# A change to a kernel

A Trainium2 kernel in raw Bass. Each change is traced through the code before it is run; then its result is given, and at the end why.

## The inputs

The reference program's inputs, by name, type and shape:

~~~text
L0_attn_query: float32 [8, 2048, 256]
L0_attn_Wq: float32 [256, 256]
L0_attn_bq: float32 [256]
L0_attn_Wk: float32 [256, 256]
L0_attn_bk: float32 [256]
L0_attn_Wv: float32 [256, 256]
L0_attn_bv: float32 [256]
L0_attn_Wo: float32 [256, 256]
L0_attn_bo: float32 [256]
L0_attn_temperature: float32 []
L0_attn_landmark_idx: int32 [64]
L0_ffn_We: float32 [8, 256, 256]
L0_ffn_be: float32 [8, 256]
L0_ffn_Wg: float32 [8, 256]
L0_ffn_bg: float32 [8]
~~~

## The kernel

This version passes the check below. Parts that the changes do not touch are left out, as marked.

~~~python
import concourse.bass as bass
from concourse import mybir
from contextlib import ExitStack
BATCH, SEQ, D, H, HD, NL, E = 8, 2048, 256, 16, 16, 64, 8
P = 128
T = BATCH * SEQ
CH = 512
CPB = SEQ // CH
NCH = T // CH
KC = D // P
HPS = H // KC
PAIRS = H // 2
TPC = CH // P
AHEAD = 3
REG = 1e-6
EPS = 1e-5
NORM_MIN = 1e-10
BIG = 3.0e38
GJ_PIECES = 4
GJ_POOL = 3
C_ID, C_HEAD, C_NEG, C_LO, C_M16, C_NSEL, C_IOTA, C_REG, C_EXP, C_BES, C_EPS, C_MINUS, C_END = (
    0, 128, 136, 200, 201, 217, 225, 233, 297, 301, 302, 306, 310)
def program(nc, xT, x, wq, wk, wv, wo, we, wg, bq, bk, bv, bo, be3, bg, temp, idx, gbase, consts, out):
    f32, f32r = mybir.dt.float32, mybir.dt.float32r
    i32, u32 = mybir.dt.int32, mybir.dt.uint32
    ALU, ACT = mybir.AluOpType, mybir.ActivationFunctionType
    w_dram = nc.dram_tensor("w_dram", [BATCH * H, NL, NL], f32).ap()
    winv_dram = nc.dram_tensor("winv_dram", [(BATCH + 1) * H, NL, NL], f32).ap()
    xT_v = xT.rearrange("(k p) t -> p k t", p=P)
    x_v = x.rearrange("(c t p) d -> c p t d", t=TPC, p=P)
    out_v = out.rearrange("(c t p) d -> c p t d", t=TPC, p=P)
    ctx = ExitStack()
    with ctx:
        def sb(name, shape, dt=f32):
            return ctx.enter_context(nc.sbuf_tensor(name, shape, dt))
        def sem(name):
            return ctx.enter_context(nc.semaphore(name))
        bank = [ctx.enter_context(nc.psum_tensor(f"bank{i}", [P, 512], f32)) for i in range(8)]
        cst = sb("cst", [P, C_END])
        ident = cst[:, C_ID:C_ID + P]
        neg_block = cst[:, C_NEG:C_NEG + 64].rearrange("p (s r) -> p s r", s=KC)
        lo_sign = cst[:, C_LO:C_LO + 1]
        neg_sel = cst[:, C_NSEL:C_NSEL + 8].rearrange("p (u i) -> p u i", u=2)
        bq_sb, bk_sb = sb("bq_sb", [P, KC]), sb("bk_sb", [P, KC])
        bv_sb, bo_sb = sb("bv_sb", [P, D]), sb("bo_sb", [P, D])
        bg_sb, temp_sb, invt = sb("bg_sb", [P, E]), sb("temp_sb", [P, 1]), sb("invt", [P, 1])
        phi_max, phi_min, tpos = sb("phi_max", [P, 1]), sb("phi_min", [P, 1]), sb("tpos", [P, 1])
        idx_sb, gbase_sb, rows_sb = sb("idx_sb", [P, 1], i32), sb("gbase_sb", [P, 4], i32), sb("rows_sb", [P, 4], i32)
        wh, wl = sb("wh", [P, 4, KC, D], f32r), sb("wl", [P, 4, KC, D], f32r)
        with nc.sbuf_tensor("inversion", [P, 2, NL * NL], f32) as inversion:
            g_all, t_all = inversion[:, 0], inversion[:, 1]
        g3 = g_all.rearrange("p (r c) -> p r c", r=NL)
        t3 = t_all.rearrange("p (r c) -> p r c", r=NL)
        w_raw = t_all[:, 0:2048].rearrange("p (w k n) -> p w k n", w=4, k=KC)
        wk_sb = [t_all[0:64, 2048 + 1024 * i:3072 + 1024 * i].rearrange("p (s h k) -> p s h k", s=KC, h=HPS)
                 for i in range(2)]
        weh, wel = sb("weh", [P, KC, E * D], f32r), sb("wel", [P, KC, E * D], f32r)
        wg_raw, wg_s = sb("wg_raw", [P, KC, E]), sb("wg_s", [P, KC, 2 * E], f32r)
        be_s = sb("be_s", [24, D], f32r)
        sel_q = sb("sel_q", [32, PAIRS, P], f32r)
        NB1 = BATCH + 1
        l2h, l2l = sb("l2h", [P, KC, NB1 * NL]), sb("l2l", [P, KC, NB1 * NL])
        nlt, nlt_cur = sb("nlt", [P, NB1, PAIRS]), sb("nlt_cur", [P, PAIRS])
        bdh, bdl = [sb("bdh0", [P, KC, HPS, NL], f32r)], [sb("bdl0", [P, KC, HPS, NL], f32r)]
        x_raw = [sb(f"x_raw{i}", [P, KC, CH]) for i in range(2)]
        xh = [sb(f"xh{i}", [P, KC, CH], f32r) for i in range(2)]
        xl = [sb(f"xl{i}", [P, KC, CH], f32r) for i in range(2)]
        kh, kl = [sb("kh0", [P, KC, CH], f32r)], [sb("kl0", [P, KC, CH], f32r)]
        sq = sb("sq", [P, KC, CH])
        augk = [sb("augk0", [64, CH], f32r)]
        aug_hi = sb("aug_hi", [32, CH], f32r)
        phi = sb("phi", [P, 8, CH])
        zt = sb("zt", [P, NB1, 4 * NL])
        attn_h, attn_l = sb("attn_h", [P, KC, CH], f32r), sb("attn_l", [P, KC, CH], f32r)
        lm_x = phi[:, 0:2, :].rearrange("p a (b d) -> p (a b) d", b=2)
        gj_f, gj_r, gj_p = sb("gj_f", [P, NL]), sb("gj_r", [P, NL]), sb("gj_p", [P, 1])
        zero_c, minus1 = sb("zero_c", [P, NL]), sb("minus1", [P, 1])
        st1, mv1, ve1, rs1, nm1 = (sb("st1", [P, TPC, 6]), sb("mv1", [P, TPC, 2]), sb("ve1", [P, TPC]),
                                   sb("rs1", [P, TPC]), sb("nm1", [P, TPC]))
        st2, mv2, ve2, rs2, nm2 = (sb("st2", [P, TPC, 6]), sb("mv2", [P, TPC, 2]), sb("ve2", [P, TPC]),
                                   sb("rs2", [P, TPC]), sb("nm2", [P, TPC]))
        nt1, nt2 = sb("nt1", [P, TPC]), sb("nt2", [P, TPC])
        lg0, lg, m8, i8 = (sb("lg0", [P, TPC, E]), sb("lg", [P, TPC, E]), sb("m8", [P, TPC, 8]),
                           sb("i8", [P, TPC, 8], u32))
        if2, gd, ge, gs, gw1, gw2 = (sb("if2", [P, TPC, 2]), sb("gd", [P, TPC]), sb("ge", [P, TPC]),
                                     sb("gs", [P, TPC]), sb("gw1", [P, TPC]), sb("gw2", [P, TPC]))
        oh1, oh2, gate, gate_h = (sb("oh1", [P, TPC, E]), sb("oh2", [P, TPC, E]),
                                  [sb(f"gate{i}", [P, TPC, E]) for i in range(2)],
                                  sb("gate_h", [P, TPC, E], f32r))
        g_st, g_t = sb("g_st", [P, TPC, 24]), sb("g_t", [24, CH], f32r)
        with ExitStack() as stage1:
            def sb1(name, shape, dt=f32):
                return stage1.enter_context(nc.sbuf_tensor(name, shape, dt))
# ... lines 94 to 143 left out
        gate_done, gate_read, gd_ready, ge_ready, gst_ready, gtr_done, gt_ready, be_done, be_added = (
            sem("gate_done"), sem("gate_read"), sem("gd_ready"), sem("ge_ready"), sem("gst_ready"),
            sem("gtr_done"), sem("gt_ready"), sem("be_done"), sem("be_added"))
        ffn_done, comb_done, part_ready, part_sum, acc_done, ln2_stats, ln2_coef, res_ready, res_stored = (
            sem("ffn_done"), sem("comb_done"), sem("part_ready"), sem("part_sum"), sem("acc_done"), sem("ln2_stats"), sem("ln2_coef"),
            sem("res_ready"), sem("res_stored"))
        block = ctx.enter_context(nc.Block())
        W_EXPS = 2 * BATCH
        def raw(ap):
            return ap.bitcast(f32)
        def rep(ap, axis, n):
            a = ap.unsqueeze(axis)
            shape = list(a.shape)
            shape[axis] = n
            return a.broadcast_to(shape)
        def in_batch(b, n=NL):
            return bass.ds(b * n, n)
        class Steps:
            def __init__(self, eng, semaphore):
                self.eng, self.sem, self.base, self.n = eng, semaphore, 0, 0
            def did(self, instruction):
                self.n += 1
                instruction.then_inc(self.sem, 1)
            def wait(self):
                self.eng.wait_ge(self.sem, self.base + self.n)
            def then(self, instruction):
                self.did(instruction)
                self.wait()
            def enter(self, i, per_turn):
                self.start = self.base + self.n
                self.per_turn, self.n = per_turn, 0
                self.base = self.start + i * per_turn
            def leave(self, turns):
                assert self.n == self.per_turn, (self.n, self.per_turn)
                self.base, self.n = self.start + turns * self.per_turn, 0
        def q_starts_batch(cc):
            return cc == CPB - 2
        def product3(outp, ah, al, bh, bl, first, last):
            nc.tensor.matmul(outp, ah, bh, start=first, stop=False)
            nc.tensor.matmul(outp, al, bh, start=False, stop=False)
            return nc.tensor.matmul(outp, ah, bl, start=False, stop=last)
# ... lines 185 to 268 left out
            def block_lo(b, at):
                for s in range(KC):
                    last = nc.gpsimd.tensor_tensor(
                        bdl[at][:, s], rep(l2l[:, s, in_batch(b)], 1, HPS),
                        rep(cst[:, C_HEAD:C_HEAD + HPS], 2, NL), ALU.mult)
                return last
# ... lines 275 to 286 left out
            def layernorm_coefs(mv, ve, rs, nt, nm, cols):
                own.then(nc.gpsimd.tensor_tensor(ve[:, cols], mv[:, cols, 1], cst[:, C_EPS:C_EPS + TPC][:, cols], ALU.add))
                own.then(nc.gpsimd.tensor_tensor(rs[:, cols], ve[:, cols], cst[:, C_EXP:C_EXP + TPC][:, cols], ALU.pow))
                own.then(nc.gpsimd.tensor_tensor(nt[:, cols], mv[:, cols, 0], rs[:, cols], ALU.mult))
                return nc.gpsimd.tensor_tensor(nm[:, cols], nt[:, cols], cst[:, C_MINUS:C_MINUS + TPC][:, cols], ALU.mult)
            def block_lo_q(b):
                for s in range(KC):
                    nc.gpsimd.tensor_tensor(bdl[0][:, s], rep(l2l[:, s, in_batch(b)], 1, HPS),
                                            rep(cst[:, C_HEAD:C_HEAD + HPS], 2, NL), ALU.mult).then_inc(qbdl_ready, 1)
            def split_lo(c, at):
                pool.wait_ge(xqh_ready, c + 1)
                nc.gpsimd.tensor_tensor(xl[at][:], x_raw[at][:], raw(xh[at][:]), ALU.subtract).then_inc(xql_ready, 1)
            def attn_lo(c, s):
                pool.wait_ge(attnh_ready, 2 * c + s + 1)
                nc.gpsimd.tensor_tensor(attn_l[:, s], attn[:, s], raw(attn_h[:, s]), ALU.subtract).then_inc(attnl_ready, 1)
            def residual(c):
                pool.wait_ge(xt_loaded, 16 * (c + 1))
                nc.gpsimd.tensor_tensor(x_tok[:], x_tok[:], rep(bo_sb[:], 1, TPC), ALU.add).then_inc(xb_ready, 1)
            def ln1(c):
                pool.wait_ge(ln1_stats, c + 1)
                layernorm_coefs(mv1, ve1, rs1, nt1, nm1, slice(0, TPC)).then_inc(ln1_coef, 1)
            def sum_parts(p, t):
                pool.wait_ge(part_ready, 8 * p + 2 * t + 3)
                own.then(nc.gpsimd.tensor_tensor(part[:, 0], part[:, 0], part[:, 1], ALU.add))
                nc.gpsimd.tensor_tensor(part[:, 0, 0:D], part[:, 0, 0:D], part[:, 0, D:2 * D], ALU.add).then_inc(part_sum, 1)
            def ln2(p, t):
                pool.wait_ge(ln2_stats, TPC * p + t + 1)
                layernorm_coefs(mv2, ve2, rs2, nt2, nm2, slice(t, t + 1)).then_inc(ln2_coef, 1)
# ... lines 315 to 351 left out
        def _(act):
            def split_hi(at, ready):
                nc.scalar.activation(xh[at][:], x_raw[at][:], ACT.Copy).then_inc(ready, 1)
# ... lines 355 to 378 left out
            def exps(c, t):
                for s in range(KC):
                    n = 2 * t + s
                    act.wait_ge(dist_done, W_EXPS + 8 * c + n + 1)
                    if s == 0:
                        act.wait_ge(z_done, TPC * c + t + 1)
                    nc.scalar.activation(phi[:, n], bank[6 + s][:], ACT.Exp, scale=invt[:]).then_inc(exp_done, 1)
            def keys(c, at):
                for s in range(KC):
                    act.wait_ge(kproj_done, 2 * (c + 1) + s + 1)
                    if s == 0:
                        act.wait_ge(norm_done, c + 1)
                    nc.scalar.activation(kh[at][:, s], bank[2 + s][:], ACT.Identity, bias=bk_sb[:, s:s + 1])
                    nc.scalar.activation(sq[:, s], bank[2 + s][:], ACT.Square, bias=bk_sb[:, s:s + 1]).then_inc(s_ready, 1)
# ... lines 393 to 403 left out
                    exps(c, 0)
                    act.wait_ge(dist_done, W_EXPS + 8 * c)
                    keys(c + 1, cc % 2)
                    exps(c, 1)
                    exps(c, 2)
                    exps(c, 3)
                    act.wait_ge(x_loaded[cc % 2], 16 * (2 * b + cc // 2 + 2))
                    act.wait_ge(vproj_done, 2 * (c + 1))
                    split_hi((cc + 1) % 2, xh_ready)
                    if cc == CPB - 1:
                        act.wait_ge(z_done, TPC * (c + 2))
                        nc.scalar.activation(zt[:, bass.ds(b, 1), :].rearrange("p a z -> p (a z)"),
                                             bank[5][:, 0:4 * NL], ACT.Copy).then_inc(zt_saved, 1)
            act.wait_ge(zt_saved, BATCH + 1)
            nc.scalar.activation(zt[:, BATCH, :], zt[:, 0, :], ACT.Copy).then_inc(zt_saved, 1)
            act.wait_ge(zt_saved, BATCH + 2)
            def z_of_batch(b):
                act.wait_ge(ztr_done, b)
                nc.scalar.activation(zt_cur[:], zt[:, bass.ds(b, 1), :].rearrange("p a z -> p (a z)"),
                                     ACT.Copy).then_inc(zt_cur_ready, 1)
            def norms_of_batch(b):
                nc.scalar.activation(nlt_cur[:], nlt[:, bass.ds(b, 1), :].rearrange("p a i -> p (a i)"),
                                     ACT.Copy).then_inc(nlt_ready, 1)
                act.wait_ge(nlt_ready, b + 1)
            def z_landmark_major(b):
                act.wait_ge(ztr_done, b + 1)
                act.wait_ge(y_done, b)
                nc.scalar.activation(zk[:], bank[5][0:64, :], ACT.Copy).then_inc(zk_ready, 1)
            def queries(c):
                for s in range(KC):
                    act.wait_ge(qproj_done, 2 * c + s + 1)
                    if s == 0:
                        act.wait_ge(qdist_done, PAIRS * c)
                        act.wait_ge(qnorm_done, c)
                    nc.scalar.activation(kh[0][:, s], bank[6 + s][:], ACT.Identity, bias=bq_sb[:, s:s + 1])
                    nc.scalar.activation(sq[:, s], bank[6 + s][:], ACT.Square, bias=bq_sb[:, s:s + 1]).then_inc(qs_ready, 1)
            def q_exps(c, pairs):
                for i in pairs:
                    act.wait_ge(qdist_done, PAIRS * c + i + 1)
                    if i % 4 == 0:
                        act.wait_ge(out_done, 2 * c)
                    nc.scalar.activation(phi[:, i], bank[6 + i % 2][:], ACT.Exp,
                                         bias=nlt_cur[:, i:i + 1], scale=invt[:]).then_inc(qexp_done, 1)
            def attn_hi(c, s):
                act.wait_ge(attn_ready, 2 * c + s + 1)
                act.wait_ge(wo_done, 2 * c)
                nc.scalar.activation(attn_h[:, s], attn[:, s], ACT.Copy).then_inc(attnh_ready, 1)
            def query_hi(c, at, turn):
                act.wait_ge(xq_loaded[at], 16 * (turn + 1))
                act.wait_ge(qproj_done, 2 * c - 2)
                split_hi(at, xqh_ready)
            def normalise_rows(c, at):
                act.wait_ge(ln1_coef, c + 1)
                for t in range(TPC):
                    nc.scalar.activation(x1[at][:, t], x1[at][:, t], ACT.Identity, bias=nm1[:, t:t + 1],
                                         scale=rs1[:, t:t + 1]).then_inc(x1_ready, 1)
            def x1_hi(c, at):
                for tp in range(2):
                    act.wait_ge(x1t_done, 2 * c + tp + 1)
                    nc.scalar.activation(x1h[at][:, :, tp * 256:tp * 256 + 256].rearrange("p k (t j) -> p t k j", t=2),
                                         bank[tp][:].rearrange("p (t k j) -> p t k j", t=2, k=KC),
                                         ACT.Copy).then_inc(x1h_ready, 1)
            def gate_exp(c):
                act.wait_ge(gd_ready, c + 1)
                nc.scalar.activation(ge[:], gd[:], ACT.Exp).then_inc(ge_ready, 1)
            def gates_T(c):
                act.wait_ge(gtr_done, c + 1)
                nc.scalar.activation(g_t[:], bank[1][0:24, :], ACT.Copy).then_inc(gt_ready, 1)
            def weigh(p, n, at):
                t, q = n // 4, n % 4
                act.wait_ge(ffn_done, 16 * p + n + 1)
                act.wait_ge(acc_done, TPC * p + t + 1)
                for u in range(2):
                    e = 2 * q + u
                    last = nc.scalar.activation(part[:, q // 2, u * D:(u + 1) * D], bank[3][:, u * D:(u + 1) * D],
                                                ACT.Copy, scale=gate[at][:, t, e:e + 1])
                last.then_inc(part_ready, 1)
            def result(p, t):
                act.wait_ge(ln2_coef, TPC * p + t + 1)
                if t == 0:
                    act.wait_ge(res_stored, 16 * (p + 1))
                nc.scalar.activation(y_out[:, t], acc[:, t % 2], ACT.Identity, bias=nm2[:, t:t + 1],
                                     scale=rs2[:, t:t + 1]).then_inc(res_ready, 1)
            act.wait_ge(vproj_done, 2 * (NCH + 1))
            for c in range(2):
                act.wait_ge(xq_loaded[c], 16)
                split_hi(c, xqh_ready)
            act.wait_ge(v_done, 2 * (NCH + 1))
            act.wait_ge(norm_done, NCH + 2)
            z_of_batch(0)
            norms_of_batch(0)
            queries(0)
            z_landmark_major(0)
            q_exps(0, range(PAIRS))
            act.wait_ge(winv_stored, 32)
            for i in range(2 * KC):
                act.wait_ge(we_loaded, 32 * KC)
                nc.scalar.activation(weh[:, i // 2, 1024 * (i % 2):1024 * (i % 2 + 1)], we_raw[i],
                                     ACT.Copy).then_inc(w_split_h, 1)
            attn_hi(0, 0)
            attn_hi(0, 1)
            queries(1)
            query_hi(2, 0, 1)
            q_exps(1, range(PAIRS))
            normalise_rows(0, 0)
            x1_hi(0, 0)
            gate_exp(0)
            attn_hi(1, 0)
            attn_hi(1, 1)
            queries(2)
            gates_T(0)
            with act.Fori(0, BATCH) as b:
                for cc in range(CPB):
                    p = b * CPB + cc
                    c, q = p + 1, p + 2
                    me, nxt = cc % 2, (cc + 1) % 2
                    if q_starts_batch(cc):
                        z_of_batch(b + 1)
                        act.wait_ge(qexp_done, PAIRS * (q + 1))
                        norms_of_batch(b + 1)
                    weigh(p, 1, me)
                    if q_starts_batch(cc):
                        z_landmark_major(b + 1)
                    q_exps(q, range(0, 2))
                    normalise_rows(c, nxt)
                    q_exps(q, range(2, 4))
                    weigh(p, 3, me)
                    x1_hi(c, nxt)
                    q_exps(q, range(4, 6))
                    query_hi(q + 1, nxt, 2 * b + (cc + 3) // 2)
                    q_exps(q, range(6, 8))
                    weigh(p, 5, me)
                    gate_exp(c)
                    weigh(p, 7, me)
                    attn_hi(q, 0)
                    result(p, 0)
                    queries(q + 1)
                    result(p, 1)
                    weigh(p, 9, me)
                    attn_hi(q, 1)
                    gates_T(c)
                    weigh(p, 11, me)
                    weigh(p, 13, me)
                    result(p, 2)
                    weigh(p, 15, me)
                    result(p, 3)
        @block.vector
        def _(dve):
            own = Steps(dve, dve_step)
            V = nc.vector
            V.memset(zero_c[:], 0.0)
            V.memset(raw(augk[0][:]), 1.0)
            V.memset(raw(augk[1][:]), 1.0)
            own.did(V.memset(minus1[:], -1.0))
            dve.wait_ge(small_loaded, 16 * 11)
            V.reciprocal(invt[:], temp_sb[:])
            own.then(V.tensor_scalar(tpos[:], temp_sb[:], 0.0, None, ALU.is_gt))
            own.then(V.tensor_scalar(phi_min[:], tpos[:], -1.0, 1.0, ALU.mult, ALU.add))
            V.scalar_tensor_tensor(phi_max[:], phi_min[:], BIG, tpos[:], ALU.mult, ALU.add)
            mask = cst[0:32, C_M16:C_M16 + H]
            V.tensor_copy(sel_q[:].rearrange("p i (u k) -> p i u k", u=2),
                          rep(mask.rearrange("p (i u) -> p i u", u=2), 3, NL))
            for i in range(2):
                last = V.tensor_copy(augm[i][0:32], rep(mask.rearrange("p (s h) -> p s h", s=KC), 3, NL))
            V.tensor_copy(be_tmp[:], be_raw[:])
            own.then(V.tensor_copy(wg_s[:, :, 0:E], wg_raw[:]))
            V.tensor_tensor(wg_s[:, :, E:2 * E], wg_raw[:], raw(wg_s[:, :, 0:E]), ALU.subtract)
            V.scalar_tensor_tensor(be_s[:], raw(be_tmp[:]), cst[0:24, C_BES:C_BES + 1], be_raw[:], ALU.mult,
                                   ALU.add).then_inc(setup_done, 1)
            dve.wait_ge(w_split_h, 1)
            V.tensor_tensor(wl[:], w_raw, raw(wh[:]), ALU.subtract).then_inc(w_split_l, 1)
            dve.wait_ge(xh_ready, 1)
            for k in range(KC):
                last = V.tensor_tensor(xl[0][:, k], bank[k][:], raw(xh[0][:, k]), ALU.subtract)
            last.then_inc(xl_ready, 1)
            def project_lo(dst, hi, src, bias, s):
                return V.scalar_tensor_tensor(dst[:, s], src[:], bias[:, s:s + 1], raw(hi[:, s]), ALU.add, ALU.subtract)
            def norm_rows(dst, src):
                own.then(V.tensor_copy(aug_hi[:], src[0:32, :]))
                return V.scalar_tensor_tensor(dst, raw(aug_hi[:]), lo_sign[0:32, :], src[0:32, :], ALU.mult, ALU.add)
            for s in range(KC):
                dve.wait_ge(s_ready, s + 1)
                project_lo(kl[0], kh[0], bank[2 + s], bk_sb, s).then_inc(kl_done, 1)
            dve.wait_ge(kl_done, 2)
            V.tensor_scalar(l2h[:, :, 0:BATCH * NL], raw(kh[0][:]), 2.0, None, ALU.mult)
            V.tensor_scalar(l2l[:, :, 0:BATCH * NL], raw(kl[0][:]), 2.0, None, ALU.mult)
            V.tensor_scalar(l2h[:, :, BATCH * NL:], raw(kh[0][:, :, 0:NL]), 2.0, None, ALU.mult)
            V.tensor_scalar(l2l[:, :, BATCH * NL:], raw(kl[0][:, :, 0:NL]), 2.0, None, ALU.mult).then_inc(l2_ready, 1)
            dve.wait_ge(norm_done, 1)
            norm_rows(augk[0][0:32, :], bank[4]).then_inc(aug_done, 1)
            dve.wait_ge(aug_done, 1)
            V.tensor_copy(ln_rows[32:64, 0:BATCH * NL], raw(augk[0][0:32, :]))
            own.then(V.tensor_copy(ln_rows[32:64, BATCH * NL:], raw(augk[0][0:32, 0:NL])))
            def block_hi(b, at, low):
                for s in range(KC):
                    V.tensor_tensor(bdh[at][:, s], rep(l2h[:, s, in_batch(b)], 1, HPS),
                                    rep(cst[:, C_HEAD:C_HEAD + HPS], 2, NL), ALU.mult)
                    if low:
                        V.tensor_tensor(bdl[at][:, s], rep(l2l[:, s, in_batch(b)], 1, HPS),
                                        rep(cst[:, C_HEAD:C_HEAD + HPS], 2, NL), ALU.mult)
                    last = V.tensor_tensor(augm[at][32:64, s], rep(ln_rows[32:64, in_batch(b)], 1, HPS),
                                           rep(cst[32:64, C_M16 + HPS * s:C_M16 + HPS * (s + 1)], 2, NL), ALU.mult)
                return last
            def kernel_matrix(b):
                for s in range(KC):
                    dve.wait_ge(exp_done, 2 * b + s + 1)
                    w = wk_sb[b % 2][:, s]
                    own.then(V.tensor_scalar(w, w, phi_max[0:64, :], phi_min[0:64, :], ALU.min, ALU.max))
                    V.tensor_tensor(w, w, rep(cst[0:64, C_REG:C_REG + NL], 1, HPS), ALU.add).then_inc(w_ready, 1)
# ... lines 613 to 620 left out
            def clamp(c, t):
                for s in range(KC):
                    n = 2 * t + s
                    dve.wait_ge(exp_done, W_EXPS + 8 * c + n + 1)
                    V.tensor_scalar(phi[:, n], phi[:, n], phi_max[:], phi_min[:], ALU.min, ALU.max).then_inc(phi_ready, 1)
            def keys_lo(c, at):
                for s in range(KC):
                    dve.wait_ge(s_ready, 2 * (c + 1) + s + 1)
                    project_lo(kl[at], kh[at], bank[2 + s], bk_sb, s).then_inc(kl_done, 1)
            def values(c, tp, at):
                dve.wait_ge(vproj_done, 2 * c + tp + 1)
                dve.wait_ge(z_done, TPC * c)
                V.tensor_tensor(v_aug[at][:, 2 * tp:2 * tp + 2, :, 0:HD],
                                bank[tp][:].rearrange("p (t h d) -> p t h d", t=2, h=H),
                                rep(bv_sb[:].rearrange("p (h d) -> p h d", h=H), 1, 2), ALU.add).then_inc(v_done, 1)
            def key_norms(c, at):
                dve.wait_ge(norm_done, c + 2)
                norm_rows(augk[at][0:32, :], bank[4]).then_inc(aug_done, 1)
            def split_lo(c, at):
                dve.wait_ge(xh_ready, c + 2)
                V.tensor_tensor(xl[at][:], x_raw[at][:], raw(xh[at][:]), ALU.subtract).then_inc(xl_ready, 1)
# ... lines 642 to 703 left out
            def queries_lo(c):
                for s in range(KC):
                    dve.wait_ge(qs_ready, 2 * c + s + 1)
                    project_lo(kl[0], kh[0], bank[6 + s], bq_sb, s).then_inc(ql_done, 1)
            def query_norms(c):
                dve.wait_ge(qnorm_done, c + 1)
                norm_rows(augk[0][0:32, :], bank[4]).then_inc(qaug_done, 1)
            def block_hi_q(b):
                for s in range(KC):
                    V.tensor_tensor(bdh[0][:, s], rep(l2h[:, s, in_batch(b)], 1, HPS),
                                    rep(cst[:, C_HEAD:C_HEAD + HPS], 2, NL), ALU.mult).then_inc(qbdh_ready, 1)
            def q_clamp(c, pairs):
                for i in pairs:
                    dve.wait_ge(qexp_done, PAIRS * (c + 1) + i + 1)
                    V.tensor_scalar(phi[:, i], phi[:, i], phi_max[:], phi_min[:], ALU.min, ALU.max).then_inc(qphi_ready, 1)
# ... lines 719 to 727 left out
            def norm_begin(c, s):
                dve.wait_ge(out_done, 2 * c + s + 1)
                dve.wait_ge(attn_ready, 2 * c + s)
                own.then(V.tensor_scalar(nrm[:], bank[5][:], NORM_MIN, None, ALU.max))
                own.did(V.reciprocal(nrm[:, 0:CH // 2], nrm[:, 0:CH // 2]))
            def norm_end(c, s):
                own.then(V.reciprocal(nrm[:, CH // 2:], nrm[:, CH // 2:]))
                if not isinstance(c, int):
                    dve.wait_ge(attnl_ready, 2 * c + s - 1)
                V.tensor_tensor(attn[:, s], bank[4][:], nrm[:], ALU.mult).then_inc(attn_ready, 1)
            def residual_stats(c, at):
                dve.wait_ge(xb_ready, c + 1)
                for t in range(TPC):
                    if t % 2 == 0:
                        dve.wait_ge(wo_done, 2 * c + t // 2 + 1)
                    V.tensor_tensor(x1[at][:, t], bank[t // 2][:, 256 * (t % 2):256 * (t % 2) + 256], x_tok[:, t],
                                    ALU.add).then_inc(h_done, 1)
                dve.wait_ge(h_done, TPC * (c + 2))
                for t in range(TPC):
                    step = V.bn_stats(st1[:, t], x1[at][:, t])
                own.then(step)
                dve.sem_inc(dve_waited, 1)
                for t in range(TPC):
                    step = V.bn_aggr(mv1[:, t], st1[:, t])
                step.then_inc(ln1_stats, 1)
            def x1_lo(c, at):
                for tp in range(2):
                    dve.wait_ge(x1h_ready, 2 * c + tp + 1)
                    V.tensor_tensor(x1l[at][:, :, tp * 256:tp * 256 + 256].rearrange("p k (t j) -> p t k j", t=2),
                                    bank[tp][:].rearrange("p (t k j) -> p t k j", t=2, k=KC),
                                    raw(x1h[at][:, :, tp * 256:tp * 256 + 256]).rearrange("p k (t j) -> p t k j", t=2),
                                    ALU.subtract).then_inc(x1l_ready, 1)
            def gates(p, at):
                dve.wait_ge(gate_done, p + 1)
                logit = bank[0][:, 0:TPC * 2 * E].rearrange("p (t e) -> p t e", t=TPC)
                own.then(V.tensor_tensor(lg0[:], logit[:, :, 0:E], rep(bg_sb[:], 1, TPC), ALU.add))
                V.tensor_tensor(lg[:], logit[:, :, E:2 * E], lg0[:], ALU.add).then_inc(gate_read, 1)
                dve.wait_ge(gate_read, p + 1)
                dve.sem_inc(dve_waited, 1)
                for t in range(TPC):
                    step = V.max(m8[:, t], lg[:, t])
                own.then(step)
                V.tensor_tensor(gd[:], m8[:, :, 1], m8[:, :, 0], ALU.subtract).then_inc(gd_ready, 1)
                for t in range(TPC):
                    step = V.max_index(i8[:, t], m8[:, t], lg[:, t])
                own.then(step)
                own.then(V.tensor_copy(if2[:], i8[:, :, 0:2]))
                iota = rep(cst[:, C_IOTA:C_IOTA + E], 1, TPC)
                V.tensor_tensor(oh1[:], iota, rep(if2[:, :, 0], 2, E), ALU.is_equal)
                V.tensor_tensor(oh2[:], iota, rep(if2[:, :, 1], 2, E), ALU.is_equal)
                dve.wait_ge(ge_ready, p + 1)
                own.then(V.tensor_scalar(gs[:], ge[:], 1.0, None, ALU.add))
                own.then(V.reciprocal(gw1[:], gs[:]))
                own.then(V.tensor_tensor(gw2[:], gw1[:], ge[:], ALU.mult))
                V.tensor_tensor(oh1[:], oh1[:], rep(gw1[:], 2, E), ALU.mult)
                own.then(V.tensor_tensor(oh2[:], oh2[:], rep(gw2[:], 2, E), ALU.mult))
                own.then(V.tensor_tensor(gate[at][:], oh1[:], oh2[:], ALU.add))
                own.then(V.tensor_copy(gate_h[:], gate[at][:]))
                V.tensor_copy(g_st[:, :, 0:E], raw(gate_h[:]))
                V.tensor_tensor(g_st[:, :, E:2 * E], gate[at][:], raw(gate_h[:]), ALU.subtract)
                V.tensor_copy(g_st[:, :, 2 * E:3 * E], raw(gate_h[:])).then_inc(gst_ready, 1)
                dve.wait_ge(gst_ready, p + 1)
            def add_bias(p, at):
                for t in range(TPC):
                    if t % 2 == 0:
                        dve.wait_ge(be_done, 2 * p + t // 2 + 1)
                    step = V.tensor_tensor(x1[at][:, t], bank[t // 2][:, 256 * (t % 2):256 * (t % 2) + 256],
                                           x1[at][:, t], ALU.add)
                step.then_inc(be_added, 1)
            def combine(p, n, at):
                t, q = n // 4, n % 4
                k = 8 * p + n // 2
                dve.wait_ge(ffn_done, 16 * p + n + 1)
                if q == 0:
                    dve.wait_ge(be_added, p + 1)
                    dve.wait_ge(res_ready, TPC * p + t + 3)
                else:
                    dve.wait_ge(comb_done, k + 1)
                a = acc[:, t % 2]
                own.then(V.scalar_tensor_tensor(a, bank[2][:, 0:D], gate[at][:, t, 2 * q:2 * q + 1],
                                                x1[at][:, t] if q == 0 else a, ALU.mult, ALU.add))
                V.scalar_tensor_tensor(a, bank[2][:, D:2 * D], gate[at][:, t, 2 * q + 1:2 * q + 2], a,
                                       ALU.mult, ALU.add).then_inc(comb_done, 1)
            def finish(p, t):
                dve.wait_ge(part_sum, TPC * p + t + 1)
                dve.wait_ge(comb_done, 8 * p + 2 * t + 3)
                V.tensor_tensor(acc[:, t % 2], acc[:, t % 2], part[:, 0, 0:D], ALU.add).then_inc(acc_done, 1)
                dve.wait_ge(acc_done, TPC * p + t + 2)
                own.then(V.bn_stats(st2[:, t], acc[:, t % 2]))
                dve.sem_inc(dve_waited, 1)
                V.bn_aggr(mv2[:, t], st2[:, t]).then_inc(ln2_stats, 1)
            dve.wait_ge(z_done, TPC * (NCH + 1))
            dve.wait_ge(winv_stored, 32)
            own.then(V.memset(y_cur[:], 0.0))
            block_hi_q(0)
            queries_lo(0)
            query_norms(0)
            q_clamp(0, range(PAIRS))
            landmark_values(0)
            norm_begin(0, 0)
            norm_end(0, 0)
            norm_begin(0, 1)
            norm_end(0, 1)
            for i in range(2 * KC):
                dve.wait_ge(w_split_h, i + 2)
                k, half = i // 2, slice(1024 * (i % 2), 1024 * (i % 2 + 1))
                V.tensor_tensor(wel[:, k, half], we_raw[i], raw(weh[:, k, half]), ALU.subtract).then_inc(w_split_l, 1)
            dve.wait_ge(w_split_l, 1 + 2 * KC)
            queries_lo(1)
            query_norms(1)
            residual_stats(0, 0)
            q_clamp(1, range(PAIRS))
            x1_lo(0, 0)
            gates(0, 0)
            norm_begin(1, 0)
            norm_end(1, 0)
            norm_begin(1, 1)
            norm_end(1, 1)
            queries_lo(2)
            query_norms(2)
            with dve.Fori(0, BATCH) as b:
                own.enter(b, CPB * (2 * 3 + 1 + 11 + 2 * TPC + TPC))
                for cc in range(CPB):
                    p = b * CPB + cc
                    c, q = p + 1, p + 2
                    me, nxt = cc % 2, (cc + 1) % 2
                    if q_starts_batch(cc):
                        dve.wait_ge(qdist_done, PAIRS * q)
                        block_hi_q(b + 1)
                    add_bias(p, me)
                    combine(p, 0, me)
                    residual_stats(c, nxt)
                    q_clamp(q, range(0, 2))
                    combine(p, 2, me)
                    if q_starts_batch(cc):
                        landmark_values(b + 1)
                    q_clamp(q, range(2, 4))
                    x1_lo(c, nxt)
                    q_clamp(q, range(4, 6))
                    finish(p, 0)
                    combine(p, 4, me)
                    norm_begin(q, 0)
                    q_clamp(q, range(6, 8))
                    gates(c, nxt)
                    combine(p, 6, me)
                    norm_end(q, 0)
                    finish(p, 1)
                    norm_begin(q, 1)
                    combine(p, 8, me)
                    norm_end(q, 1)
                    queries_lo(q + 1)
                    combine(p, 10, me)
                    query_norms(q + 1)
                    combine(p, 12, me)
                    finish(p, 2)
                    combine(p, 14, me)
                    finish(p, 3)
                own.leave(BATCH)
        @block.tensor
        def _(pe):
            mm = nc.tensor.matmul
            WK, WV, WQ, WO = range(4)
            def project_T(w, at, s, dst):
                cols = slice(s * P, (s + 1) * P)
                for k in range(KC):
                    last = product3(dst, wh[:, w, k, cols], wl[:, w, k, cols], xh[at][:, k], xl[at][:, k],
                                    k == 0, k == KC - 1)
                return last
            def square_norms(dst):
                for s in range(KC):
                    last = mm(dst[0:32, :], neg_block[:, s, :], sq[:, s], start=(s == 0), stop=(s == KC - 1))
                return last
            pe.wait_ge(small_loaded, 16 * 11)
            pe.wait_ge(gathered, 64)
            for k in range(KC):
                for i in range(4):
                    last = nc.tensor.transpose(bank[k][:, i * P:(i + 1) * P], lm_x[:, i, k * P:(k + 1) * P], ident)
                last.then_inc(lmT_done, 1)
            pe.wait_ge(w_split_l, 1)
            pe.wait_ge(xl_ready, 1)
            for s in range(KC):
                project_T(WK, 0, s, bank[2 + s][:]).then_inc(kproj_done, 1)
            pe.wait_ge(s_ready, 2)
            square_norms(bank[4]).then_inc(norm_done, 1)
            for b in range(BATCH):
                for s in range(KC):
                    for u in range(2):
                        at = b * PAIRS + s * 4
                        last = mm(bank[5][64 * u:64 * u + 64, at:at + 4], sq[:, s, b * NL:(b + 1) * NL],
                                  neg_sel[:, u, :], start=True, stop=True)
            last.then_inc(nl_done, 1)
            pe.wait_ge(aug_done, 1)
            pe.wait_ge(setup_done, 1)
            def key_dists(dst, at, tok, bd, s):
                wide = lambda a: a.rearrange("p h k -> p (h k)")
                mm(dst, kh[at][:, s, tok], wide(bdh[bd][:, s]), start=True, stop=False)
                mm(dst, kl[at][:, s, tok], wide(bdh[bd][:, s]), start=False, stop=False)
                mm(dst, kh[at][:, s, tok], wide(bdl[bd][:, s]), start=False, stop=False)
                return mm(dst, augk[at][:, tok], wide(augm[bd][:, s]), start=False, stop=True)
            for b in range(BATCH):
                pe.wait_ge(bd_ready, b + 1)
                pe.wait_ge(bdl_ready, b + 1)
                for s in range(KC):
                    if b:
                        pe.wait_ge(exp_done, 2 * b + s - 1)
                    key_dists(bank[6 + s][0:64, :], 0, slice(b * NL, (b + 1) * NL), b % 2, s).then_inc(dist_done, 1)
            def keys(c, at):
                pe.wait_ge(xh_ready, c + 2)
                pe.wait_ge(xl_ready, c + 2)
                pe.wait_ge(kl_done, 2 * (c + 1))
                for s in range(KC):
                    project_T(WK, at, s, bank[2 + s][:]).then_inc(kproj_done, 1)
            def values(c, tp, at):
                if isinstance(c, int):
                    pe.wait_ge(xl_ready, 1)
                else:
                    pe.wait_ge(v_done, 2 * c + tp - 1)
                for t in (2 * tp, 2 * tp + 1):
                    tok = slice(t * P, (t + 1) * P)
                    dst = bank[tp][:, 256 * (t % 2):256 * (t % 2) + 256]
                    for k in range(KC):
                        last = product3(dst, xh[at][:, k, tok], xl[at][:, k, tok], wh[:, WV, k], wl[:, WV, k],
                                        k == 0, k == KC - 1)
                last.then_inc(vproj_done, 1)
            def key_norms(c):
                pe.wait_ge(s_ready, 2 * (c + 2))
                pe.wait_ge(aug_done, c + 1)
                square_norms(bank[4]).then_inc(norm_done, 1)
            def dists(c, t, at):
                if t == 0:
                    pe.wait_ge(kl_done, 2 * (c + 2))
                    pe.wait_ge(aug_done, c + 2)
                for s in range(KC):
                    pe.wait_ge(exp_done, W_EXPS + 8 * c + 2 * t + s - 1)
                    key_dists(bank[6 + s][:], at, slice(t * P, (t + 1) * P), 0, s).then_inc(dist_done, 1)
# ... lines 963 to 998 left out
            def queries(c, at):
                pe.wait_ge(xqh_ready, c + 1)
                pe.wait_ge(xql_ready, c + 1)
                for s in range(KC):
                    pe.wait_ge(qexp_done, PAIRS * c + s + 7)
                    project_T(WQ, at, s, bank[6 + s][:]).then_inc(qproj_done, 1)
            def query_norms(c):
                pe.wait_ge(qs_ready, 2 * (c + 1))
                pe.wait_ge(attn_ready, 2 * c)
                square_norms(bank[4]).then_inc(qnorm_done, 1)
            def query_dists(c, pairs):
                for i in pairs:
                    s, h0 = i // 4, 2 * (i % 4)
                    dst = bank[6 + i % 2][:]
                    if i == 0:
                        pe.wait_ge(qaug_done, c + 1)
                    if i < 2:
                        pe.wait_ge(ql_done, 2 * (c + 1))
                    else:
                        pe.wait_ge(qexp_done, PAIRS * c + i + 7)
                    pair = lambda a: a[:, s, h0:h0 + 2].rearrange("p u k -> p (u k)")
                    product3(dst, pair(bdh[0]), pair(bdl[0]), kh[0][:, s], kl[0][:, s], True, False)
                    mm(dst, sel_q[:, i], augk[0][0:32, :], start=False, stop=True).then_inc(qdist_done, 1)
            def z_transposes(b):
                pe.wait_ge(zt_cur_ready, b + 1)
                pe.sem_inc(pe_waited, 1)
                for g in range(4):
                    last = nc.tensor.transpose(bank[5][0:64, g * P:(g + 1) * P], zt_cur[:, g * NL:(g + 1) * NL], ident)
                last.then_inc(ztr_done, 1)
            def landmark_solve(b):
                pe.wait_ge(zk_ready, b + 1)
                pe.wait_ge(winv_loaded, 16 * (b + 1))
                pe.sem_inc(pe_waited, 1)
                for head in range(H):
                    u, i = head % 2, head // 2
                    last = mm(bank[4][64 * u:64 * u + 64, 32 * i:32 * i + 32], winv_sb[:, head, :],
                              zk[:, 32 * head:32 * head + 32], start=True, stop=True)
                last.then_inc(y_done, 1)
            def attention(c, half):
                pe.wait_ge(qphi_ready, PAIRS * c + 4 * half + 4)
                pe.wait_ge(attn_ready, 2 * c + half)
                for n, dst in ((0, bank[4]), (32, bank[5])):
                    for j in range(4):
                        last = mm(dst[32 * j:32 * j + 32, :], y_cur[:, 4 * half + j, n:n + 32], phi[:, 4 * half + j],
                                  start=True, stop=True)
                last.then_inc(out_done, 1)
            def output_projection(p):
                pe.wait_ge(attnl_ready, 2 * (p + 1))
                pe.wait_ge(be_added, p)
                for tp in range(2):
                    for t in (2 * tp, 2 * tp + 1):
                        tok = slice(t * P, (t + 1) * P)
                        dst = bank[tp][:, 256 * (t % 2):256 * (t % 2) + 256]
                        for k in range(KC):
                            last = product3(dst, attn_h[:, k, tok], attn_l[:, k, tok], wh[:, WO, k], wl[:, WO, k],
                                            k == 0, k == KC - 1)
                    last.then_inc(wo_done, 1)
# ... lines 1056 to 1059 left out
                        for k in range(KC):
                            at = 256 * (t % 2) + 128 * k
                            last = nc.tensor.transpose(bank[tp][:, at:at + P], x1[at_x][:, t, k * P:(k + 1) * P], ident)
                    last.then_inc(x1t_done, 1)
            def gate_logits(p, at):
                pe.wait_ge(x1l_ready, 2 * (p + 1))
                for t in range(TPC):
                    tok = slice(t * P, (t + 1) * P)
                    for k in range(KC):
                        for u, a in enumerate((x1h[at], x1l[at])):
                            last = mm(bank[0][:, 16 * t:16 * t + 16], a[:, k, tok], wg_s[:, k],
                                      start=(k == 0 and u == 0), stop=(k == KC - 1 and u == 1))
                last.then_inc(gate_done, 1)
            def gate_transposes(p):
                pe.wait_ge(gst_ready, p + 1)
                for t in range(TPC):
                    last = nc.tensor.transpose(bank[1][0:24, t * P:(t + 1) * P], g_st[:, t], ident)
                last.then_inc(gtr_done, 1)
            def bias_term(p):
                pe.wait_ge(gt_ready, p + 1)
                pe.wait_ge(gate_read, p + 1)
                for tp in range(2):
                    for t in (2 * tp, 2 * tp + 1):
                        last = mm(bank[tp][:, 256 * (t % 2):256 * (t % 2) + 256], g_t[:, t * P:(t + 1) * P], be_s[:],
                                  start=True, stop=True)
                    last.then_inc(be_done, 1)
            def experts(p, n, at):
                t, q = n // 4, n % 4
                tok = slice(t * P, (t + 1) * P)
                pe.wait_ge((comb_done, part_ready)[n % 2], 8 * p + n // 2 + 1)
                cols = slice(512 * q, 512 * (q + 1))
                for k in range(KC):
                    last = product3(bank[2 + n % 2][:], x1h[at][:, k, tok], x1l[at][:, k, tok], weh[:, k, cols],
                                    wel[:, k, cols], k == 0, k == KC - 1)
                last.then_inc(ffn_done, 1)
            pe.wait_ge(exp_done, W_EXPS + 8 * NCH)
            pe.wait_ge(kl_done, 2 * (NCH + 2))
            pe.wait_ge(v_done, 2 * (NCH + 1))
            pe.wait_ge(aug_done, NCH + 2)
            pe.wait_ge(zt_saved, BATCH + 1)
            z_transposes(0)
            queries(0, 0)
            query_norms(0)
            pe.wait_ge(qbdh_ready, KC)
            pe.wait_ge(qbdl_ready, KC)
            query_dists(0, range(PAIRS))
            landmark_solve(0)
            pe.wait_ge(y_ready, 1)
            attention(0, 0)
            attention(0, 1)
            queries(1, 1)
            query_norms(1)
            output_projection(0)
            query_dists(1, range(PAIRS))
            x1_transposes(0, 0)
            gate_logits(0, 0)
            attention(1, 0)
            attention(1, 1)
            queries(2, 0)
            query_norms(2)
            gate_transposes(0)
            pe.wait_ge(w_split_l, 1 + 2 * KC)
            with pe.Fori(0, BATCH) as b:
                for cc in range(CPB):
                    p = b * CPB + cc
                    c, q = p + 1, p + 2
                    me, nxt = cc % 2, (cc + 1) % 2
                    bias_term(p)
                    experts(p, 0, me)
                    experts(p, 1, me)
                    output_projection(c)
                    if q_starts_batch(cc):
                        pe.wait_ge(attn_ready, 2 * q)
                        z_transposes(b + 1)
                        pe.wait_ge(qbdh_ready, KC * (b + 2))
                        pe.wait_ge(qbdl_ready, KC * (b + 2))
                    query_dists(q, range(0, 2))
                    experts(p, 2, me)
                    if q_starts_batch(cc):
                        landmark_solve(b + 1)
                    query_dists(q, range(2, 4))
                    experts(p, 3, me)
                    x1_transposes(c, nxt)
                    query_dists(q, range(4, 6))
                    experts(p, 4, me)
                    if q_starts_batch(cc):
                        pe.wait_ge(y_ready, b + 2)
                    attention(q, 0)
                    query_dists(q, range(6, 8))
                    experts(p, 5, me)
                    gate_logits(c, nxt)
                    experts(p, 6, me)
                    experts(p, 7, me)
                    attention(q, 1)
                    experts(p, 8, me)
                    queries(q + 1, nxt)
                    experts(p, 9, me)
                    experts(p, 10, me)
                    gate_transposes(c)
                    experts(p, 11, me)
                    query_norms(q + 1)
                    for n in range(12, 16):
                        experts(p, n, me)
def shape_constants():
    import numpy as np
    c = np.zeros((P, C_END), np.float32)
    part = np.arange(P)
    c[:, C_ID:C_ID + P] = np.eye(P)
    c[:, C_HEAD:C_HEAD + HPS] = part[:, None] // HD == np.arange(HPS)
    for s in range(KC):
        c[:, C_NEG + 32 * s:C_NEG + 32 * (s + 1)] = -(np.arange(32) % H == (HPS * s + part // HD)[:, None]).astype(np.float32)
    c[:, C_LO] = -(part % 32 >= 16).astype(np.float32)
    c[:, C_M16:C_M16 + H] = part[:, None] % 16 == np.arange(H)
    for u in range(2):
        c[:, C_NSEL + 4 * u:C_NSEL + 4 * (u + 1)] = -(part[:, None] // HD == 2 * np.arange(4) + u).astype(np.float32)
    c[:, C_IOTA:C_IOTA + E] = np.arange(E)
    c[0:NL, C_REG:C_REG + NL] = REG * np.eye(NL)
    c[:, C_EXP:C_EXP + TPC] = -0.5
    c[16:24, C_BES] = -1.0
    c[:, C_EPS:C_EPS + TPC] = EPS
    c[:, C_MINUS:C_MINUS + TPC] = -1.0
    return c
def kernel(**inputs):
    import numpy as np
    import concourse.bacc as bacc
    from concourse.bass_utils import run_bass_kernel_spmd
    a = {k: np.asarray(v) for k, v in inputs.items()}
    rows = a["L0_attn_query"].reshape(T, D)
    x = np.concatenate([rows, rows[:2 * CH]])
    x_t = np.ascontiguousarray(np.concatenate([rows, rows[:AHEAD * CH]]).T)
    def columns(v):
        return np.ascontiguousarray(v.reshape(KC, P).T)
    def every_partition(v):
        return np.ascontiguousarray(np.broadcast_to(v.reshape(1, -1), (P, v.size)))
    first_row = (2 * np.arange(4)[None, :] + np.arange(P)[:, None] // NL) * SEQ
    arrays = {
        "xT": x_t, "x": x,
        "wq": a["L0_attn_Wq"].T, "wk": a["L0_attn_Wk"].T, "wv": a["L0_attn_Wv"].T, "wo": a["L0_attn_Wo"].T,
        "we": a["L0_ffn_We"].transpose(2, 0, 1).reshape(D, E * D), "wg": a["L0_ffn_Wg"].T,
        "bq": columns(a["L0_attn_bq"]), "bk": columns(a["L0_attn_bk"]),
        "bv": every_partition(a["L0_attn_bv"]), "bo": every_partition(a["L0_attn_bo"]),
        "be3": np.tile(a["L0_ffn_be"], (3, 1)), "bg": every_partition(a["L0_ffn_bg"]),
        "temp": every_partition(a["L0_attn_temperature"]),
        "idx": np.tile(a["L0_attn_landmark_idx"], 2).reshape(P, 1),
        "gbase": first_row.astype(np.int32), "consts": shape_constants(),
    }
    nc = bacc.Bacc("TRN2", target_bir_lowering=False, num_devices=1)
    arrays = {f"in_{k}": np.ascontiguousarray(v) for k, v in arrays.items()}
    args = [nc.dram_tensor(k, v.shape, mybir.dt.from_np(v.dtype), kind="ExternalInput").ap() for k, v in arrays.items()]
    out = nc.dram_tensor("out", (T, D), mybir.dt.float32, kind="ExternalOutput").ap()
    program(nc, *args, out)
    r = run_bass_kernel_spmd(nc, [arrays], core_ids=[0])
    return r.results[0]["out"].reshape(BATCH, SEQ, D)
~~~

## The check

Each version is built for the chip and then run in the instruction-level simulator with its race detector on. The run must end, and the outputs must be finite and agree with the reference within bounds. A version can fail by a data race, a semaphore race, a deadlock, NaN or inf, wrong values, a read of memory that it has not written, or a refusal by the build. The simulator fills memory that was never written with NaN and refuses most reads of bytes that still belong to an earlier tile.

## Change 1, to the kernel above

~~~diff
--- before.py
+++ after.py
@@ -16,6 +16,7 @@
 EPS = 1e-5
 NORM_MIN = 1e-10
 BIG = 3.0e38
+BANK_ORDER = (*range(12), 13, 12, 15, 14)
 GJ_PIECES = 4
 GJ_POOL = 3
 C_ID, C_HEAD, C_NEG, C_LO, C_M16, C_NSEL, C_IOTA, C_REG, C_EXP, C_BES, C_EPS, C_MINUS, C_END = (
@@ -471,7 +472,7 @@
                 nc.scalar.activation(g_t[:], bank[1][0:24, :], ACT.Copy).then_inc(gt_ready, 1)
             def weigh(p, n, at):
                 t, q = n // 4, n % 4
-                act.wait_ge(ffn_done, 16 * p + n + 1)
+                act.wait_ge(ffn_done, 16 * p + BANK_ORDER.index(n) + 1)
                 act.wait_ge(acc_done, TPC * p + t + 1)
                 for u in range(2):
                     e = 2 * q + u
@@ -797,7 +798,7 @@
             def combine(p, n, at):
                 t, q = n // 4, n % 4
                 k = 8 * p + n // 2
-                dve.wait_ge(ffn_done, 16 * p + n + 1)
+                dve.wait_ge(ffn_done, 16 * p + BANK_ORDER.index(n) + 1)
                 if q == 0:
                     dve.wait_ge(be_added, p + 1)
                     dve.wait_ge(res_ready, TPC * p + t + 3)
@@ -868,18 +869,18 @@
                     combine(p, 4, me)
                     norm_begin(q, 0)
                     q_clamp(q, range(6, 8))
+                    norm_end(q, 0)
+                    combine(p, 6, me)
+                    finish(p, 1)
                     gates(c, nxt)
-                    combine(p, 6, me)
-                    norm_end(q, 0)
-                    finish(p, 1)
                     norm_begin(q, 1)
                     combine(p, 8, me)
                     norm_end(q, 1)
                     queries_lo(q + 1)
                     combine(p, 10, me)
                     query_norms(q + 1)
+                    finish(p, 2)
                     combine(p, 12, me)
-                    finish(p, 2)
                     combine(p, 14, me)
                     finish(p, 3)
                 own.leave(BATCH)
@@ -1127,13 +1128,13 @@
                     bias_term(p)
                     experts(p, 0, me)
                     experts(p, 1, me)
-                    output_projection(c)
                     if q_starts_batch(cc):
                         pe.wait_ge(attn_ready, 2 * q)
                         z_transposes(b + 1)
                         pe.wait_ge(qbdh_ready, KC * (b + 2))
                         pe.wait_ge(qbdl_ready, KC * (b + 2))
                     query_dists(q, range(0, 2))
+                    output_projection(c)
                     experts(p, 2, me)
                     if q_starts_batch(cc):
                         landmark_solve(b + 1)
@@ -1158,7 +1159,7 @@
                     gate_transposes(c)
                     experts(p, 11, me)
                     query_norms(q + 1)
-                    for n in range(12, 16):
+                    for n in BANK_ORDER[12:]:
                         experts(p, n, me)
 def shape_constants():
     import numpy as np
~~~

### Trace

1. Hunks in order.
 - A constant `BANK_ORDER` = 0..11, 13, 12, 15, 14.
 - `weigh` (ACT) and `combine` (DVE) now wait on `ffn_done` at the index of n in that order; banks 3 and 2.
 - DVE loop: `norm_end(q, 0)`, `combine(p, 6)` and `finish(p, 1)` now stand before `gates(c, nxt)`. `finish(p, 2)` now stands before `combine(p, 12)`. These touch `nrm`, `attn`, `acc`, `gate`, bank 0, and semaphores `attn_ready`, `comb_done`, `acc_done`, `gd_ready`.
 - PE loop: `output_projection(c)` (banks 0, 1) moves behind `query_dists(q, range(0, 2))` (banks 6, 7).
 - PE tail: experts issue as 13, 12, 15, 14.

2. Does the tail numbering fit? PE issues 13, 12, 15, 14, so `ffn_done` reaches 16p+13, +14, +15, +16 in that order, and matmuls complete in program order. `weigh(13)` waits 16p+13, `combine(12)` 16p+14, `weigh(15)` 16p+15, `combine(14)` 16p+16. Each n below 12 keeps its index. The numbers agree.

3. Can the tail stall? `experts(13)` needs `part_ready` 8p+7, `experts(12)` needs `comb_done` 8p+7, `experts(15)` needs `part_ready` 8p+8, which is `weigh(13)`. That one waits `acc_done` 4p+4, given by `finish(p, 2)`, whose own needs are `part_sum` 4p+3 and `comb_done` 8p+7, that is `weigh(11)` and `combine(10)`. None of those depends on experts 12 to 15. The tail by itself runs.

4. Is `acc` safe with `finish(p, 2)` earlier? It uses `acc[:, 0]`; `combine(p, 12)` writes `acc[:, 1]` behind `dve.wait_ge(res_ready, TPC * p + t + 3)`. The slots differ and the guard is kept.

5. `output_projection(c)` later: it still waits `attnl_ready` 2(p+2) and `be_added` p+1. `residual_stats(c)` stands behind its `wo_done` wait. The first two `query_dists` write banks 6 and 7 and need no `wo_done`; with `q_starts_batch`, their `qbdh_ready` comes from `block_hi_q(b + 1)`, ahead of `add_bias` on DVE. No loop of waits appears here.

6. `norm_end(q, 0)` before `gates`: the `did` in `norm_begin` is covered by the next `own.then`, which waits for the whole count. The per-turn total is unaltered, since only the order changes. `attn_ready` merely comes earlier.

7. What does `finish(p, 1)` need, now that it precedes `gates(c, nxt)`? It opens with `dve.wait_ge(part_sum, TPC * p + t + 1)`: for p = 0, `part_sum` >= 2. The increment is in Pool's `sum_parts(0, 1)`, which waits `part_ready` at `8 * p + 2 * t + 3` = 5.

8. Which weighs make 5? `weigh` increments once per call. `experts(0, 1)` already waits `part_ready` 1 before any `weigh` can have run, so a starting credit is present in the omitted setup. With a credit of 1, the waits of `sum_parts` at 3 and 5 mean two and four weighs, exactly the parts summed (q // 2 = 0 and 1 of each token tile). A larger credit would let t = 0 read `part[:, 1]` before `weigh(3)`, in the passing version too. So 5 means `weigh(0, 1)`, 3, 5 and 7.

9. When can `weigh(0, 7)` issue? The ACT loop reads `weigh(p, 5, me)`, `gate_exp(c)`, `weigh(p, 7, me)`. ACT's stream runs in order. `gate_exp(1)` begins `act.wait_ge(gd_ready, c + 1)`, so `gd_ready` >= 2. The prologue's `gates(0, 0)` gave 1. The second increment is the `.then_inc(gd_ready, 1)` inside `gates(1, nxt)` on DVE.

10. In the new DVE order `gates(1, 1)` stands after `finish(0, 1)`. The circle is: DVE in `finish(0, 1)` waits for `part_sum` 2; Pool waits for `part_ready` 5; ACT must pass `gate_exp(1)` to run `weigh(0, 7)`; `gate_exp(1)` waits for `gd_ready` 2; that lies behind `finish(0, 1)` on DVE. Could another increment open it? No other printed line raises `gd_ready`, and Pool's unseen call order cannot bypass the `part_ready` wait inside `sum_parts`.

11. Is the point reached? `combine(0, 6)` needs `ffn_done` 7; `experts(0, 6)` follows `gate_logits(1)` and needs `combine(0, 4)`, which precedes. DVE therefore gets to `finish(0, 1)`. In the old order `gates(1)` came first, so `gd_ready` was 2 by then.

12. Weighing: the tail reorder, the moved projection and the earlier `norm_end` hold on the printed lines. The move of `finish(p, 1)` ahead of `gates(c)` closes a cycle among DVE, Pool and ACT in the first loop pass, on every schedule. The forecast is a deadlock at p = 0.

Verdict before the run: it deadlocks (chance of passing: 3 in 100).

### Result

The version deadlocked.

~~~text
DeadlockException: Deadlock detected!
simulate(): machine quiescent with 19 timeline(s) still parked — deadlock:
  Core 0: ACT waits for DVE, DVE waits for PL, PL waits for ACT.
  The program has branches, so an instruction said to be still to come may never run.
  Core 0: ACT is stuck at I-1526 (Activation, kernel.py:469): gd_ready (Sem180) is 1 and must be >= 2. DVE I-3415 (TensorTensor, kernel.py:771) would add 1, but comes 15 instructions after I-3390, where DVE is stuck; 3 more instructions would add 
~~~

## Trying a fix

Step 10 names this circle. The message's `gd_ready` 1 against 2 is `gate_exp(1)` on ACT; I-3415 is the `gd` subtraction in `gates(1, 1)`, behind DVE's stop at I-3390, which fits `finish(0, 1)`. PL is Pool in `sum_parts(0, 1)`. The text ends cut.

~~~diff
--- before.py
+++ after.py
@@ -872,6 +872,6 @@
                     norm_end(q, 0)
                     combine(p, 6, me)
+                    gates(c, nxt)
                     finish(p, 1)
-                    gates(c, nxt)
                     norm_begin(q, 1)
                     combine(p, 8, me)
~~~

`gates(c, nxt)` again raises `gd_ready` before `finish(p, 1)` waits, so ACT reaches `weigh(p, 7)` and Pool can sum. `norm_end(q, 0)` and `combine(p, 6)` stay early; the latter needs only `experts(p, 6)`, behind `gate_logits(c)`. The turn's step count is unaltered. The remaining risk is that the first stop hid a race or stall from the moved projection, the tail or `finish(p, 2)`, through Pool's left-out order. The printed waits speak for a pass. Chance of passing: 85 in 100.

The patched version passed the check.

The run confirms that this order ends without a deadlock and with outputs in bounds; it was not run on a chip. The patch cures the fault but gives up `finish(p, 1)` ahead of `gates(c, nxt)`. Moving `gate_exp(c)` behind `weigh(p, 7, me)` on ACT would also open this circle on the printed lines; it depends on Pool's left-out order. In the forecast "needs only" is false: `combine(p, 6)` also waits for `comb_done` 8p+4.

## Why change 1 failed

The deciding rule comes from the code: each engine passes its waits in program order. Before the change, `gates` ran ahead of `finish(p, 1)`, and that protected the same ACT lines. A chip would hang too (not run), since the Trainium skill's page on debugging hangs lists unsatisfiable semaphore waits as a cause.

The trace in hindsight. The forecast was right, by the true cause. Steps 7 to 10 decided it, and their counts recompute.

Step 8 inferred the starting credit of `part_ready` from left-out setup, and step 10 did without Pool's unseen call order; the reported ring agrees with both. The patched version keeps the tail reorder, the moved projection, the earlier `norm_end(q, 0)` and the earlier `finish(p, 2)`, so its pass supports steps 2 to 6 in the simulator.

To carry over. When a block on one engine is moved ahead of another that raises a semaphore, follow the moved block's waits through every engine's in-order stream, and check that none needs an instruction standing behind a wait that only the passed block's increment can satisfy.
